# A change to a kernel

A Trainium2 kernel in raw Bass. Each change is traced through the code before it is run; then its result is given, and at the end why.

## The inputs

From the reference program:

~~~python
kernel_name = 'mk_conv_preact_d4_conv_nchw16_r4_758e38'
~~~

The reference program's inputs, by name, type and shape:

~~~text
x: float32 [8, 16, 128, 128]
L0_conv_weights: float32 [16, 16, 3, 3]
L0_conv_biases: float32 [16]
L2_conv_weight: float32 [16, 16, 3, 3]
L3_conv_K: float32 [3, 3, 16, 16]
~~~

## The kernel

This version passes the check below. Parts that the changes do not touch are left out, as marked.

~~~python
import copy
import concourse.bass as bass
import numpy as np
from concourse import mybir
from contextlib import ExitStack
B, C, H, W = 8, 16, 128, 128
G = 8
GC = C // G
EPS = 1e-5
TAPS = 3
WIN = 8
OUT_ROWS = WIN - TAPS + 1
NBLK = -(-H // OUT_ROWS)
LAST_ROW = H + 1 - WIN
OP = OUT_ROWS * C
FULL = (NBLK - 1) * OUT_ROWS
SPLIT_G = [(0, 4), (4, 4), (8, 4), (12, 4), (16, 4), (20, 2)]
NG = len(SPLIT_G)
WN = TAPS * OP
NMAT = 4
ROUNDS = C // (2 * NMAT)
NCHK = C // NMAT
STEPS = 5
K_IDENT = 0
K_SEL = K_IDENT + 128
K_RES = K_SEL + 128
K_TAP = K_RES + WN
K_HOT = K_TAP + TAPS * OUT_ROWS
K_EDGE = K_HOT + G
K_SHARE = K_EDGE + 4
K_ALL = K_SHARE + 4
def window_row(k):
    return OUT_ROWS * k - 1 if k < NBLK - 1 else LAST_ROW
# ... lines 34 to 52 left out
    for dy in range(TAPS):
# ... lines 54 to 62 left out
def at(per, b, n=0):
    return b * per + n
def wait(eng, sem, value):
    if isinstance(value, int) and value <= 0:
        return
    eng.wait_ge(sem, value)
def build(nc, x, w0, b0, w2, w3, consts, y, rows_dram):
    f32, f32r = mybir.dt.float32, mybir.dt.float32r
    ALU, ACT, AX = mybir.AluOpType, mybir.ActivationFunctionType, mybir.AxisListType
    ctx = ExitStack()
    with ctx:
        def sb(name, shape, dt=f32):
            return ctx.enter_context(nc.sbuf_tensor(name, shape, dt))
        def pb(name, shape):
            return ctx.enter_context(nc.psum_tensor(name, shape, f32))
        def sem(name):
            return ctx.enter_context(nc.semaphore(name))
# ... lines 80 to 84 left out
        tap_mask = cst[:, K_TAP:K_TAP + TAPS * OUT_ROWS].rearrange("p (d r) -> p d r", d=TAPS)
# ... lines 86 to 97 left out
        s_toep = sem("s_toep")
# ... lines 99 to 125 left out
        cA, cC = Conv("A", w0), Conv("C", w2)
        cD = Conv("D", w3, cA.d)
        cA1 = copy.copy(cA)
        cA1.win, cA1.d, cA1.out, cA1.w, cA1.scaled = cC.win, cC.d, cC.out, cC.w, cC.scaled
        cA1.col = sb("col_A1", [128, 16])
        cA1.mv = sb("mv_A1", [128, 2, 2])
        cA1.bn = sb("bn_A1", [128, NBLK // 3 + 1, 6])
        s_pad = sem("pad_C_ready")
        bias = sb("bias", [OP, 1])
        x1 = sb("x1", [H, C, W])
        x2 = sb("x2", [H, C, W])
        DN = sb("DN", [H, C, W])
# ... lines 138 to 142 left out
        R = [[sb(f"R{s}{j}", [128, NMAT, 128]) for j in range(2)] for s in range(2)]
        V = [sb(f"V{ch}", [128, NMAT, 128]) for ch in range(NCHK)]
        U = [sb(f"U{ch}", [128, NMAT, 128]) for ch in range(NCHK)]
# ... lines 146 to 157 left out
        s_x1 = sem("x1_rows_loaded")
        s_x1_pool = sem("x1_rows_0_loaded_by_pool")
        sB_bn, sB_sum, sB_ve, sB_sd, sB_ready = (sem(f"rows_B_{n}") for n in ("stat", "sum", "var", "sqrt", "ready"))
# ... lines 161 to 183 left out
        s_y = sem("y_stored")
        s_yrow = sem("y_last_row_stored")
        s_y_pool = sem("y_stored_by_pool")
        s_tail = [sem(f"last_win_D{p}_loaded") for p in range(3)]
        block = ctx.enter_context(nc.Block())
        SP_X, POOL_X = (0, 1, 2, 5), (3, 4)
        n_xs_sp = sum(SPLIT_G[g][1] for g in SP_X)
        n_x = NBLK - n_xs_sp
        n_x1 = NBLK
        POOL_ROWS = (1, 4)
        n_x1_pool = sum(SPLIT_G[g][1] for g in POOL_ROWS)
        def x1_moved(b):
            return at(16 * n_x1, b, -16 * n_x1_pool)
        n_xs = NCHK + 2
        n_x2 = NG + 1
        n_x3 = 5
        n_y = NBLK
        def load_x(eng, b, g):
            second = isinstance(b, int) and b == 1
            win = (cA1 if second else cA).win
            by_sp, by_pool = (s_xsp1, s_xpool1) if second else (s_xsp, cA.s_win)
            if second:
                eng.wait_ge(s_zero, 2)
            else:
                wait(eng, cA.s_dl, at(NG, b - 1, g + 1))
            k0, kn = SPLIT_G[g]
            for k in range(k0, k0 + kn):
                h0 = window_row(k)
                lo, hi = max(h0, 0), min(h0 + WIN, H)
                eng.dma_start(win[(lo - h0) * C:(hi - h0) * C, k, :],
                              x[bass.ds(b, 1), :, lo:hi, :].rearrange("b c h w -> (b h) c w"))\
                    .then_inc(by_sp if g in SP_X else by_pool, 16)
        def rows_from_windows(eng, b, g, done=s_x1):
            if g == 0:
                wait(eng, s_keep, at(1, b))
                wait(eng, s_U, at(NCHK, b - 1, 2))
            eng.wait_ge(cA.s_out, at(NG, b, g + 1))
            k0, kn = SPLIT_G[g]
            out = (cA1 if isinstance(b, int) and b == 1 else cA).out
            for k in range(k0, k0 + kn):
                if k < NBLK - 1:
                    eng.dma_start(x1[OUT_ROWS * k:OUT_ROWS * (k + 1), :, :], out[:, k, :])\
                        .then_inc(done, 16)
                else:
                    first = FULL - (LAST_ROW + 1)
                    eng.dma_start(x1[FULL:H, :, :], out[first * C:OP, k, :]).then_inc(s_x1, 16)
        def store_x2(sp, b, ch):
            if ch == 0:
                wait(sp, cC.s_win, at(16 * n_x2, b))
            sp.wait_ge(s_x2, at(NCHK, b, ch + 1))
            cs = slice(NMAT * ch, NMAT * (ch + 1))
            sp.dma_start(rows_dram[1:H + 1, cs, :], x2[:, cs, :]).then_inc(s_xs, 16)
        def store_x2_edges(sp, b):
            sp.wait_ge(s_x2, at(NCHK, b, NCHK))
            sp.dma_start(rows_dram[0:1, :, :], x2[H - 1:H, :, :]).then_inc(s_xs, 16)
            sp.dma_start(rows_dram[H + 1:H + 2, :, :], x2[0:1, :, :]).then_inc(s_xs, 16)
        def load_x2(sp, b, g):
            if g == 0:
                wait(sp, cC.s_dl, at(NG, b))
                if isinstance(b, int) and b == 0:
                    sp.wait_ge(cA.s_dl, 2 * NG)
                sp.wait_ge(s_xs, at(16 * n_xs, b, 16 * n_xs))
            k0, kn = SPLIT_G[g]
            regular = min(kn, NBLK - 1 - k0)
            def windows(first_row, n):
                return bass.AP(tensor=rows_dram.tensor, offset=rows_dram.offset + first_row * C * W,
                               ap=[[W, WIN * C], [OUT_ROWS * C * W, n], [1, W]])
            sp.dma_start(cC.win[:, k0:k0 + regular, :], windows(OUT_ROWS * k0, regular)).then_inc(cC.s_win, 16)
            if regular < kn:
                sp.dma_start(cC.win[:, NBLK - 1:NBLK, :], windows(LAST_ROW + 1, 1)).then_inc(cC.s_win, 16)
        def windows_from_windows(sp, b):
            sp.wait_ge(cC.s_out, at(NG, b, NG))
            wait(sp, cD.s_dl, at(NG, b))
            o, w, last = cC.out, cD.win, NBLK - 1
            above = window_row(last) - OUT_ROWS * (last - 1)
            below = OUT_ROWS * last - (LAST_ROW + 1)
            sp.dma_start(w[C:C + OP, :, :], o[:, :, :]).then_inc(cD.s_win, 16)
            sp.dma_start(w[0:C, 1:last, :], o[OP - C:OP, 0:last - 1, :]).then_inc(cD.s_win, 16)
            sp.dma_start(w[0:C, last, :], o[above * C:(above + 1) * C, last - 1, :]).then_inc(cD.s_win, 16)
            sp.dma_start(w[(WIN - 1) * C:, 0:last - 1, :], o[0:C, 1:last, :]).then_inc(cD.s_win, 16)
            sp.dma_start(w[(WIN - 1) * C:, last - 1, :], o[below * C:(below + 1) * C, last, :])\
                .then_inc(cD.s_win, 16)
        TAIL = [(0, 9, 3), (9, 18, 5), (18, NBLK, NG)]
        def windows_from_windows_last(sp):
            o, w, last = cC.out, cD.win, NBLK - 1
            wait(sp, cD.s_dl, at(NG, B - 1))
            for (k0, k1, groups), s in zip(TAIL, s_tail):
                sp.wait_ge(cC.s_out, at(NG, B - 1, groups))
                sp.dma_start(w[C:C + OP, k0:k1, :], o[:, k0:k1, :]).then_inc(s, 16)
                a0, a1 = max(k0, 1), min(k1, last)
                sp.dma_start(w[0:C, a0:a1, :], o[OP - C:OP, a0 - 1:a1 - 1, :]).then_inc(s, 16)
                b1 = min(k1, last - 1)
                sp.dma_start(w[(WIN - 1) * C:, k0:b1, :], o[0:C, k0 + 1:b1 + 1, :]).then_inc(s, 16)
            above = window_row(last) - OUT_ROWS * (last - 1)
            below = OUT_ROWS * last - (LAST_ROW + 1)
            sp.dma_start(w[0:C, last, :], o[above * C:(above + 1) * C, last - 1, :]).then_inc(s_tail[-1], 16)
            sp.dma_start(w[(WIN - 1) * C:, last - 1, :], o[below * C:(below + 1) * C, last, :])\
                .then_inc(s_tail[-1], 16)
        def store_y(sp, b, groups=range(NG), done=None):
            done = done or s_y
            def rows(lo, hi):
                return y[bass.ds(b, 1), :, lo:hi, :].rearrange("b c h w -> (b h) c w")
            wait(sp, s_ycol, at(1, b, 1))
            if 0 in groups:
                sp.dma_start(rows(H - 1, H), cC.out[OP - C:OP, NBLK - 1, :]).then_inc(s_yrow, 16)
            for g in groups:
                k0, kn = SPLIT_G[g]
                wait(sp, cD.s_out, at(NG, b, g + 1))
                for k in reversed(range(k0, k0 + kn)):
                    if k < NBLK - 1:
                        sp.dma_start(rows(OUT_ROWS * k, OUT_ROWS * (k + 1)), cD.out[:, k, :]).then_inc(done, 16)
                    else:
                        first = FULL - (LAST_ROW + 1)
                        sp.dma_start(rows(FULL, H - 1), cD.out[first * C:OP - C, k, :]).then_inc(done, 16)
        def newton(dve, link, inv, ve, sd, t1, t2):
            link(dve.reciprocal(t1, sd))
            link(dve.tensor_tensor(t2, t1, t1, ALU.mult))
            link(dve.tensor_tensor(t2, t2, ve, ALU.mult))
            link(dve.tensor_scalar(t2, t2, -0.5, 1.5, ALU.mult, ALU.add))
            link(dve.tensor_tensor(inv, t1, t2, ALU.mult))
        class Chain:
            def __init__(self, eng, s, per, b, done=0):
                self.eng, self.s, self.per, self.b, self.n = eng, s, per, b, done
            def __call__(self, ins):
                self.n += 1
                ins.then_inc(self.s, 1)
                self.eng.wait_ge(self.s, at(self.per, self.b, self.n))
        MEAN, NEG, VE, SD, T1, T2, INV, OUTB, DEV, ADD, SPARE, PART, SUM = 0, 1, 2, 3, 4, 5, 6, 7, 8, 10, 12, 13, 14
        def col(c, j, n=1, rows=128):
            return c.col[0:rows, j:j + n]
        NWIN_1, NWIN_2, NWIN_3 = 3, 8, 5
        NWIN = NWIN_1 + NWIN_2 + NWIN_3 + 2
        def is_tail(c, b):
            return c is cD and isinstance(b, int) and b == B - 1
        def shares(dve, link, c, b, main, last):
            rows, j = (OP, 2) if is_tail(c, b) else (128, 0)
            link(dve.tensor_tensor(col(c, PART, rows=rows), last, share[0:rows, j + 1:j + 2], ALU.mult))
            dve.scalar_tensor_tensor(col(c, SUM, rows=rows), main, share[0:rows, j:j + 1],
                                     col(c, PART, rows=rows), ALU.mult, ALU.add).then_inc(c.s_stat, 1)
        def win_stats_1(dve, c, b, *parts):
            n, last = (n_x3 if c is cD else n_x), NBLK // 3
            tail = is_tail(c, b)
            rows, src = (OP, cC.out) if tail else (128, c.win)
            for part in parts:
                turn = b if c is cD or (isinstance(b, int) and b == 0) else b - 1
                if c is cA1 and part < 2:
                    dve.wait_ge(*((s_xsp1, 16 * n_xs_sp), (s_xpool1, 16 * n))[part])
                elif c is cA and part == 0:
                    dve.wait_ge(s_xsp, at(16 * n_xs_sp, turn, 16 * n_xs_sp))
                elif not tail and c is not cA1 and part == (1 if c is cA else 0):
                    dve.wait_ge(c.s_win, at(16 * n, turn, 16 * n))
                for j in (range(3), range(3, 6), range(6, last))[part]:
                    if tail:
                        dve.wait_ge(cC.s_out, at(NG, b, (3 * j + 2) // SPLIT_G[0][1] + 1))
                    dve.bn_stats(c.bn[0:rows, j, :], src[:, 3 * j:3 * j + 3, :])
                if part == 2:
                    link = Chain(dve, c.s_chain, NWIN, b)
                    link(dve.bn_stats(c.bn[0:rows, last, :], src[:, NBLK - 1, :]))
                    dve.memset(col(c, SPARE), 0.0)
                    dve.bn_aggr(c.mv[0:rows, 0, :], c.bn[0:rows, 0:last, :])
                    link(dve.bn_aggr(c.mv[0:rows, 1, :], c.bn[0:rows, last, :]))
                    shares(dve, link, c, b, c.mv[0:rows, 0, 0:1], c.mv[0:rows, 1, 0:1])
                    assert link.n == NWIN_1
        def win_stats_2(dve, c, b):
            link = Chain(dve, c.s_chain, NWIN, b, NWIN_1)
            rows = OP if is_tail(c, b) else 128
            dve.wait_ge(c.s_sum, at(2, b, 1))
            link(dve.tensor_copy(col(c, MEAN), win_ps[:, 0:1]))
            dev2 = col(c, DEV, 2, rows=rows)
            link(dve.tensor_scalar(dev2, c.mv[0:rows, :, 0], col(c, MEAN, rows=rows), None, ALU.subtract))
            link(dve.tensor_tensor(dev2, dev2, dev2, ALU.mult))
            link(dve.tensor_tensor(dev2, dev2, c.mv[0:rows, :, 1], ALU.add))
            shares(dve, link, c, b, col(c, DEV, rows=rows), col(c, DEV + 1, rows=rows))
            if is_tail(c, b):
                dve.wait_ge(s_tail[0], 16 * 3)
                dve.wait_ge(s_tail[2], 16 * 5)
            link(dve.tensor_scalar(col(c, ADD, 2), edge_drop, col(c, MEAN), None, ALU.mult))
            link(dve.tensor_scalar(col(c, NEG), col(c, MEAN), -1.0, None, ALU.mult))
            dve.tensor_scalar(c.win[:, 0, :], c.win[:, 0, :], edge_keep[:, 0:1], col(c, ADD),
                              ALU.mult, ALU.add)
            if c is not cD:
                link(dve.tensor_tensor(col(c, OUTB, rows=OP), col(c, MEAN, rows=OP), bias[:, :], ALU.add))
            else:
                link(dve.tensor_copy(col(c, OUTB), col(c, MEAN)))
            dve.tensor_scalar(c.win[:, NBLK - 1, :], c.win[:, NBLK - 1, :], edge_keep[:, 1:2],
                              col(c, ADD + 1), ALU.mult, ALU.add).then_inc(c.s_fix, 1)
            assert link.n == NWIN_1 + NWIN_2
        def win_stats_3(dve, c, b):
            link = Chain(dve, c.s_chain, NWIN, b, NWIN_1 + NWIN_2)
            dve.wait_ge(c.s_sum, at(2, b, 2))
            dve.tensor_scalar(col(c, VE), win_ps[:, 1:2], EPS, None, ALU.add).then_inc(c.s_ve, 1)
            dve.wait_ge(c.s_sd, at(1, b, 1))
            newton(dve, link, col(c, INV), col(c, VE), col(c, SD), col(c, T1), col(c, T2))
        def win_weights(dve, c, b):
            conv_weights(dve, Chain(dve, c.s_chain, NWIN, b, NWIN - 2), c, b, col(c, INV))
        def conv_weights(dve, link, c, b, inv):
            if c is not cA1:
                wait(dve, c.s_acc, at(NG, b))
            if c is cC and isinstance(b, int) and b == 0:
                dve.wait_ge(cA.s_acc, 2 * NG)
            link(dve.scalar_tensor_tensor(c.scaled[:, :], c.base[:, :], inv, residual, ALU.mult, ALU.add))
            link(dve.tensor_copy(c.w[:, 0, :], c.scaled[:, :]))
            dve.tensor_tensor(c.w[:, 1, :], c.scaled[:, :], c.w[:, 0, :].bitcast(f32), ALU.subtract)\
                .then_inc(c.s_w, 1)
        def low_parts(dve, c, b, g):
            k0, kn = SPLIT_G[g]
            dve.wait_ge(c.s_dh, at(NG, b, g + 1))
            dve.scalar_tensor_tensor(c.d[:, 1, k0:k0 + kn, 1:W + 1], c.win[:, k0:k0 + kn, :], col(c, MEAN),
                                     c.d[:, 0, k0:k0 + kn, 1:W + 1].bitcast(f32),
                                     ALU.subtract, ALU.subtract).then_inc(c.s_dl, 1)
        def high_parts(act, c, b, g):
            k0, kn = SPLIT_G[g]
            if c is cD:
                if isinstance(b, int) and b + 2 >= B:
                    act.wait_ge(cA.s_acc, at(NG, B))
                else:
                    act.wait_ge(cA.s_acc, at(NG, b + 2, g + 1))
            if is_tail(c, b) and g == 0:
                act.wait_ge(s_tail[1], 16 * 3)
            if g == 0:
                act.wait_ge(c.s_fix, at(1, b, 1))
                if c is not cA1:
                    wait(act, c.s_acc, at(NG, b))
                if c is cC and isinstance(b, int) and b == 0:
                    act.wait_ge(cA.s_acc, 2 * NG)
                if c is cA:
                    wait(act, cD.s_acc, at(NG, b - 2))
                if c is cC:
                    act.wait_ge(c.s_win, at(16 * n_x2, b, 16 * n_x2))
            act.activation(c.d[:, 0, k0:k0 + kn, 1:W + 1], c.win[:, k0:k0 + kn, :], ACT.Identity,
                           bias=col(c, NEG)).then_inc(c.s_dh, 1)
        def win_mean(pe, c, b):
            rows = OP if is_tail(c, b) else 128
            pe.wait_ge(c.s_stat, at(2, b, 1))
            pe.matmul(win_ps[:, 0:1], same_group[0:rows, :], col(c, SUM, rows=rows), start=True, stop=True)\
                .then_inc(c.s_sum, 1)
        def win_var(pe, c, b):
            rows = OP if is_tail(c, b) else 128
            pe.wait_ge(c.s_stat, at(2, b, 2))
            pe.matmul(win_ps[:, 1:2], same_group[0:rows, :], col(c, SUM, rows=rows), start=True, stop=True)\
                .then_inc(c.s_sum, 1)
        NROW = 4 + 5
        def row_stats_1(dve, rows, s_bn, half):
            for g in range(half * G // 2, (half + 1) * G // 2):
                ins = dve.bn_stats(st[:, g, :], rows[:, GC * g:GC * (g + 1), :])
            if half == 1:
                ins.then_inc(s_bn, 1)
        def row_stats_2(dve, link, s_bn, s_sum, t, b):
            mean = t[:, 0, :]
            halves = st[:, :, :].rearrange("p g (a t) -> p (g a) t", t=3)
            dve.wait_ge(s_bn, at(2, b, 1))
            dve.wait_ge(s_sum, at(2, b, 1))
            link(dve.tensor_reduce(mean, row_ps[:, 0:2 * G].rearrange("p (g a) -> p g a", a=2), AX.X, ALU.add))
            d, sq = dev[:, 0, :], dev[:, 1, :]
            link(dve.tensor_tensor(d.rearrange("p (g a) -> p g a", a=2),
                                   halves[:, :, 1].rearrange("p (g a) -> p g a", a=2),
                                   mean.unsqueeze(2).broadcast_to([128, G, 2]), ALU.subtract))
            link(dve.scalar_tensor_tensor(sq, d, float(GC * W // 2), d, ALU.mult, ALU.mult))
            dve.tensor_tensor(sq, sq, halves[:, :, 2], ALU.add).then_inc(s_bn, 1)
        def row_stats_3(dve, link, s_sum, s_ve, t, b):
            dve.wait_ge(s_sum, at(2, b, 2))
            link(dve.tensor_reduce(t[:, 4, :], row_ps[:, 2 * G:4 * G].rearrange("p (g a) -> p g a", a=2),
                                   AX.X, ALU.add))
            dve.tensor_scalar(t[:, 2, :], t[:, 4, :], EPS, None, ALU.add).then_inc(s_ve, 1)
        def row_stats_4(dve, link, s_sd, t, b):
            dve.wait_ge(s_sd, at(1, b, 1))
            newton(dve, link, t[:, 1, :], t[:, 2, :], t[:, 3, :], t[:, 4, :], t[:, 5, :])
        def row_mean(pe, s_bn, s_sum, b):
            pe.wait_ge(s_bn, at(2, b, 1))
            pe.matmul(row_ps[:, 0:2 * G], ones_mean[:, :],
                      st[:, :, :].rearrange("p g (a t) -> p (g a) t", t=3)[:, :, 1],
                      start=True, stop=True).then_inc(s_sum, 1)
        def row_var(pe, s_bn, s_sum, b):
            pe.wait_ge(s_bn, at(2, b, 2))
            pe.matmul(row_ps[:, 2 * G:4 * G], ones_var[:, :], dev[:, 1, :], start=True, stop=True)\
                .then_inc(s_sum, 1)
        def conv_group(pe, c, b, g, prev, beside=False):
            k0, kn = SPLIT_G[g]
            if g == 0:
                pe.wait_ge(c.s_w, at(1, b, 1))
            pe.wait_ge(c.s_dl, at(NG, b, g + 1))
            if c is cC:
                pe.wait_ge(s_pad, at(NG, b, g + 1))
            if beside and g < 2:
                pe.wait_ge(s_V0, at(NCHK, b + 1, 2 + g + 1))
            elif g >= 2:
                pe.wait_ge(c.s_out, at(NG, b, g - 1))
            elif prev is not None:
                pe.wait_ge(prev[0].s_out, at(NG, prev[1], NG - 1 + g))
            n = 0
            for dx in range(TAPS):
                for wp, dp in ((0, 0), (0, 1), (1, 0)):
                    ins = pe.matmul(conv_ps[g % 2][0:OP, 0:kn, :], c.w[:, wp, dx * OP:(dx + 1) * OP],
                                    c.d[:, dp, k0:k0 + kn, dx:dx + W], start=n == 0, stop=n == 8)
                    n += 1
            ins.then_inc(c.s_acc, 1)
        def conv_out(act, c, b, g):
            k0, kn = SPLIT_G[g]
            act.wait_ge(c.s_acc, at(NG, b, g + 1))
            if g == 0:
                if c is cA:
                    wait(act, s_x1, x1_moved(b) if not isinstance(b, int) or b else 0)
                if c is cC and isinstance(b, int) and b == 0:
                    act.wait_ge(s_x1, x1_moved(2))
                if c is cC:
                    wait(act, cD.s_win, at(16 * n_x3, b))
                    wait(act, s_ycol, at(1, b))
                    wait(act, s_yrow, at(16, b))
                if c is cD:
                    wait(act, s_y, at(16 * n_y, b))
            wn = W - 1 if c is cD else W
            act.activation(c.out[:, k0:k0 + kn, 0:wn], conv_ps[g % 2][0:OP, 0:kn, 0:wn], ACT.Identity,
                           bias=col(c, OUTB, rows=OP)).then_inc(c.s_out, 1)
        def copy_column(pool, out, in_):
            p, *n = out.shape
            ones = ones_all[0:p, 0:int(np.prod(n))]
            if len(n) == 3:
                ones = ones.rearrange("p (a k o) -> p a k o", a=n[0], o=1)
            else:
                ones = ones.unsqueeze(2)
            return pool.tensor_tensor(out, in_, ones, ALU.mult)
        def y_column(pool, i):
            pool.wait_ge(cC.s_out, at(NG, i, NG))
            wait(pool, s_y, at(16 * n_y, i))
            copy_column(pool, cD.out[:, :, W - 1:W], cC.out[:, :, W - 1:W]).then_inc(s_ycol, 1)
        per_R = NCHK * (STEPS - 1)
        per_V = NCHK * (STEPS - 1)
        per_Vp = NCHK * STEPS
        T_ps = [V_ps[0], V_ps[1], conv_ps[0], conv_ps[1]]
        def n_R(r, k, s):
            return 2 * (STEPS - 1) * r + 2 * k + s + 1
        def n_Vp(r, k, s):
            return 2 * STEPS * r + 2 * k + s + 1
        def sp_cycle(sp, i, prev, nxt, nxt2):
            if prev:
                windows_from_windows(sp, i - 1)
            if nxt2:
                for g in SP_X:
                    load_x(sp, i + 2, g)
            store_x2(sp, i, 0)
            store_x2(sp, i, 1)
            if nxt:
                for g in range(NG):
                    rows_from_windows(sp, i + 1, g)
            store_x2(sp, i, 2)
            store_x2(sp, i, 3)
            store_x2_edges(sp, i)
            for g in range(NG):
                load_x2(sp, i, g)
            if prev:
                store_y(sp, i - 1)
        def pe_gram(pe, b, ch):
            s = ch % 2
            if ch >= 2:
                pe.wait_ge(s_R, at(per_R, b, n_R(0, STEPS - 2, s)))
            for m in range(NMAT):
                ins = pe.matmul(R_ps[s][:, m, :], DN[:, NMAT * ch + m, :], DN[:, NMAT * ch + m, :],
                                start=True, stop=True)
            ins.then_inc(s_Gr, 1)
        def pe_norms(pe, b, prev, nxt):
            wait(pe, s_x2, at(NCHK, b))
            for ch in range(NCHK):
# ... lines 546 to 548 left out
                if ch >= 2:
                    if isinstance(b, int) and b < 2:
                        pe.wait_ge(cA.s_out, at(NG, 1, NG + ch - 3))
                    else:
                        pe.wait_ge(cD.s_out, at(NG, b - 2, NG + ch - 3))
                for m in range(NMAT):
# ... lines 555 to 570 left out
        def pe_step(pe, b, r, k):
            for s in range(2):
# ... lines 573 to 591 left out
                ins.then_inc(s_Vp, 1)
        def pe_cycle(pe, i, prev, nxt, nxt2):
            pe_norms(pe, i, prev, nxt)
            if nxt and prev:
# ... lines 596 to 622 left out
        def pe_end(pe):
            i = B - 1
            for g in range(NG):
                conv_group(pe, cC, i, g, (cD, i - 1))
            win_mean(pe, cD, i)
            win_var(pe, cD, i)
            for g in range(NG):
                conv_group(pe, cD, i, g, (cC, i))
        def act_sqrt(act, s_ve, s_sd, out, in_, b):
            act.wait_ge(s_ve, at(1, b, 1))
            act.activation(out, in_, ACT.Sqrt).then_inc(s_sd, 1)
# ... lines 634 to 645 left out
        def act_step(act, b, r, k, s):
            act.wait_ge(s_Rp, at(per_R, b, n_R(r, k, s)))
            if k > 0:
                act.wait_ge(s_Vp, at(per_Vp, b, n_Vp(r, k - 1, s)))
            act.activation(R[s][(k + 1 + r) % 2][:, :, :], R_ps[s][:, :, :], ACT.Copy).then_inc(s_R, 1)
        def win_sqrt(act, c, b):
            act_sqrt(act, c.s_ve, c.s_sd, col(c, SD), col(c, VE), b)
        def keep_x1(act, b):
            wait(act, s_xs, at(16 * n_xs, b))
            c1 = NMAT * NCHK // 2
            act.activation(x2[:, c1:C, :], x1[:, c1:C, :], ACT.Copy).then_inc(s_keep, 1)
        def act_cycle(act, i, prev, nxt, nxt2):
            act_norms(act, i, prev, nxt)
            for k in range(STEPS - 1):
# ... lines 660 to 692 left out
        def act_end(act):
            i = B - 1
            for g in range(2, NG):
                high_parts(act, cC, i, g)
            for g in range(NG):
                conv_out(act, cC, i, g)
            win_sqrt(act, cD, i)
            for g in range(NG):
                high_parts(act, cD, i, g)
            for g in range(NG):
                conv_out(act, cD, i, g)
        NROW_B = NROW + 1
        perB = NROW_B + 5
        perRC = NROW + 7
        def dve_norms(dve, b, prev, nxt):
# ... lines 708 to 734 left out
            link(dve.tensor_tensor(scl[:, 2, :].rearrange("p (g a) -> p g a", a=GC),
                                   scl[:, 1, :].rearrange("p (g a) -> p g a", a=GC),
                                   tB[:, 4, :].unsqueeze(2).broadcast_to([128, G, GC]), ALU.mult))
            dve.tensor_scalar(scl[:, 3, :], scl[:, 2, :], -1.0, None, ALU.mult).then_inc(s_sc, 1)
            dve_R0(dve, b, 1)
        def dve_R0(dve, b, ch):
# ... lines 741 to 749 left out
        def dve_step(dve, b, r, k, s):
            ch = 2 * r + s
            dve.wait_ge(s_Vp, at(per_Vp, b, n_Vp(r, k, s)))
            if k == 0:
                dve.wait_ge(s_V0s, at(NCHK, b, ch + 1))
                if ch == 0:
                    dve.wait_ge(s_sc, at(1, b, 1))
                for m in range(NMAT):
                    ins = dve.scalar_tensor_tensor(V[ch][:, m, :], V_ps[s][:, m, :],
                                                   scl[:, 3, NMAT * ch + m:NMAT * ch + m + 1],
                                                   U[ch][:, m, :], ALU.mult, ALU.add)
                ins.then_inc(s_V, 1)
            elif k < STEPS - 1:
                dve.wait_ge(s_V, at(per_V, b, n_R(r, k - 1, s)))
                dve.tensor_tensor(V[ch][:, :, :], V_ps[s][:, :, :], V[ch][:, :, :], ALU.add).then_inc(s_V, 1)
            else:
                dve.wait_ge(s_U, at(NCHK, b, ch + 1))
                if ch == 0:
                    wait(dve, s_xs, at(16 * n_xs, b))
                dve.tensor_tensor(x2[:, NMAT * ch:NMAT * (ch + 1), :], V_ps[s][:, :, :],
                                  U[ch][:, :, :], ALU.add).then_inc(s_x2, 1)
        def dve_rows_C_mean(dve, link, b):
            row_stats_2(dve, link, sC_bn, sC_sum, tC, b)
            link(dve.tensor_tensor(pick[:, 0, :], tC[:, 0, :], onehot, ALU.mult))
            link(dve.tensor_reduce(col(cC, MEAN), pick[:, 0, :], AX.X, ALU.add))
            dve.tensor_scalar(col(cC, NEG), col(cC, MEAN), -1.0, None, ALU.mult).then_inc(cC.s_fix, 1)
            link(dve.tensor_copy(col(cC, OUTB), col(cC, MEAN)))
        def dve_rows_C_weights(dve, link, b):
            row_stats_4(dve, link, sC_sd, tC, b)
            link(dve.tensor_tensor(pick[:, 1, :], tC[:, 1, :], onehot, ALU.mult))
            link(dve.tensor_reduce(col(cC, INV), pick[:, 1, :], AX.X, ALU.add))
            conv_weights(dve, link, cC, b, col(cC, INV))
            assert link.n == perRC, link.n
        def dve_rows_B_end(dve, link, b):
            row_stats_4(dve, link, sB_sd, tB, b)
            link(dve.tensor_tensor(tB[:, 4, :], tB[:, 2, :], tB[:, 1, :], ALU.mult))
            assert link.n == NROW_B, link.n
        def dve_cycle(dve, i, prev, nxt, nxt2):
            dve_norms(dve, i, prev, nxt)
            if nxt and prev:
                low_parts(dve, cA, i + 1, 0)
                low_parts(dve, cA, i + 1, 1)
            for k in range(STEPS):
                for s in range(2):
                    dve_step(dve, i, 0, k, s)
                    if nxt and (k, s) == (0, 1) and prev:
                        win_stats_3(dve, cA, i + 1)
                    if nxt and (k, s) == (1, 0) and prev:
                        win_weights(dve, cA, i + 1)
                    if nxt and prev and (1, 1) <= (k, s) <= (3, 0):
                        low_parts(dve, cA, i + 1, 2 * k + s - 1)
                    if prev and (k, s) == (3, 1):
                        win_stats_1(dve, cD, i - 1, 0)
            if prev and nxt:
                win_stats_1(dve, cD, i - 1, 1, 2)
            dve_R0(dve, i, 2)
            dve_R0(dve, i, 3)
            if prev and nxt:
                win_stats_2(dve, cD, i - 1)
            if nxt2:
                win_stats_1(dve, cA, i + 2, 0)
            if prev and nxt:
                win_stats_3(dve, cD, i - 1)
                win_weights(dve, cD, i - 1)
            if not nxt:
                win_stats_1(dve, cD, i - 1, 1, 2)
            for k in range(STEPS):
                for s in range(2):
                    dve_step(dve, i, 1, k, s)
                    if nxt2 and (k, s) in ((0, 1), (1, 0)):
                        win_stats_1(dve, cA, i + 2, 1 + k)
                    if prev and nxt and (k, s) == (1, 1):
                        dve.wait_ge(s_x1, x1_moved(i + 2))
                        row_stats_1(dve, x1, sB_bn, 0)
                    if prev and nxt and (k, s) == (2, 0):
                        row_stats_1(dve, x1, sB_bn, 1)
                    if not nxt and (k, s) == (1, 0):
                        win_stats_2(dve, cD, i - 1)
                    if not nxt and (k, s) == (2, 1):
                        win_stats_3(dve, cD, i - 1)
                    if not nxt and (k, s) == (3, 0):
                        win_weights(dve, cD, i - 1)
                    if prev and (k, s) == (2, 1):
                        low_parts(dve, cD, i - 1, 0)
                    if prev and nxt and (k, s) == (3, 1):
                        link_B = Chain(dve, s_chainB, perB, i + 1)
                        row_stats_2(dve, link_B, sB_bn, sB_sum, tB, i + 1)
                    if prev and (k, s) == (3, 1):
                        low_parts(dve, cD, i - 1, 1)
                    if prev and (k, s) == (4, 0):
                        low_parts(dve, cD, i - 1, 2)
            if not prev:
                dve.wait_ge(s_x1, x1_moved(i + 2))
                row_stats_1(dve, x1, sB_bn, 0)
                row_stats_1(dve, x1, sB_bn, 1)
                link_B = Chain(dve, s_chainB, perB, i + 1)
                row_stats_2(dve, link_B, sB_bn, sB_sum, tB, i + 1)
                dve.wait_ge(sB_bn, at(2, i + 1, 2))
            dve.wait_ge(s_x2, at(NCHK, i, NCHK))
            row_stats_1(dve, x2, sC_bn, 0)
            if nxt:
                row_stats_3(dve, link_B, sB_sum, sB_ve, tB, i + 1)
            row_stats_1(dve, x2, sC_bn, 1)
            if prev:
                low_parts(dve, cD, i - 1, 3)
                low_parts(dve, cD, i - 1, 4)
            link = Chain(dve, s_chainC, perRC, i)
            dve_rows_C_mean(dve, link, i)
            if prev:
                low_parts(dve, cD, i - 1, 5)
            row_stats_3(dve, link, sC_sum, sC_ve, tC, i)
            if nxt:
                dve_rows_B_end(dve, link_B, i + 1)
            dve_rows_C_weights(dve, link, i)
            low_parts(dve, cC, i, 0)
            low_parts(dve, cC, i, 1)
        def dve_end(dve):
            for g in range(2, NG):
                low_parts(dve, cC, B - 1, g)
            win_stats_1(dve, cD, B - 1, 0, 1, 2)
            win_stats_2(dve, cD, B - 1)
# ... lines 871 to 874 left out
        def pool_DN(pool, b):
            pool.wait_ge(sB_bn, at(2, b, 2))
            wait(pool, s_Gr, at(NCHK, b))
            for ch in range(NCHK):
                gs = slice(ch * NMAT // GC, (ch + 1) * NMAT // GC)
                pool.tensor_tensor(
                    DN[:, NMAT * ch:NMAT * (ch + 1), :].rearrange("p (g a) w -> p g (a w)", a=GC),
                    x1[:, NMAT * ch:NMAT * (ch + 1), :].rearrange("p (g a) w -> p g (a w)", a=GC),
                    tB[:, 0, gs].unsqueeze(2).broadcast_to([128, NMAT // GC, GC * W]),
                    ALU.subtract).then_inc(s_DN, 1)
        def pool_pads(pool, b, *groups):
            for g in groups:
                k0, kn = SPLIT_G[g]
                pool.wait_ge(cC.s_dl, at(NG, b, g + 1))
                d = cC.d[:, :, k0:k0 + kn, :]
                copy_column(pool, d[:, :, :, 0:1], d[:, :, :, W:W + 1].bitcast(f32))
                copy_column(pool, d[:, :, :, W + 1:W + 2], d[:, :, :, 1:2].bitcast(f32)).then_inc(s_pad, 1)
        def pool_add(pool, b, ch):
            pool.wait_ge(s_V, at(per_V, b, n_R(ch // 2, STEPS - 2, ch % 2)))
            if ch == 2:
                pool.wait_ge(s_keep, at(1, b, 1))
            kept = x1 if ch < 2 else x2
            pool.tensor_tensor(U[ch][:, :, :], V[ch][:, :, :], kept[:, NMAT * ch:NMAT * (ch + 1), :],
                               ALU.add).then_inc(s_U, 1)
        def pool_cycle(pool, i, prev, nxt, nxt2):
            if prev:
                pool_pads(pool, i - 1, 2, 3, 4, 5)
            for ch in range(NCHK):
                pool.wait_ge(s_sc, at(1, i, 1))
                pool.tensor_tensor(U[ch][:, :, :], V[ch][:, :, :],
                                   scl[:, 2, NMAT * ch:NMAT * (ch + 1)].unsqueeze(2)
                                   .broadcast_to([128, NMAT, 128]), ALU.mult).then_inc(s_V0s, 1)
            if prev:
                y_column(pool, i - 1)
            pool_add(pool, i, 0)
            pool_add(pool, i, 1)
            if nxt2:
                for g in POOL_X:
                    load_x(pool, i + 2, g)
            pool_add(pool, i, 2)
            pool_add(pool, i, 3)
            if nxt:
                pool_DN(pool, i + 1)
            pool_pads(pool, i, 0, 1)
        def cycles(eng, cycle):
            cycle(eng, 0, False, True, True)
            cycle(eng, 1, True, True, True)
            with eng.Fori(2, B - 2) as i:
                cycle(eng, i, True, True, True)
            cycle(eng, B - 2, True, True, False)
            cycle(eng, B - 1, True, False, False)
        def load_taps(sp, c):
            sp.dma_start(c.compact[:, :, :, :].rearrange("p y x c -> p (y x c)"),
                         bass.AP(tensor=c.weights.tensor, offset=c.weights.offset,
                                 ap=[[0, WIN], [TAPS * TAPS * C, C], [1, TAPS * TAPS * C]]))\
                .then_inc(s_wld if c is cA else s_wrest, 16)
        @block.sync
        def _(sp):
            sp.dma_start(cst[:, :], consts).then_inc(s_cst, 16)
            load_taps(sp, cA)
            sp.wait_ge(s_zero, 1)
            for g in SP_X:
                load_x(sp, 0, g)
            load_taps(sp, cC)
            load_taps(sp, cD)
            sp.dma_start(bias[:, :], bass.AP(tensor=b0.tensor, offset=b0.offset,
                                             ap=[[0, OUT_ROWS], [1, C], [1, 1]])).then_inc(s_wrest, 16)
            for g in SP_X:
                load_x(sp, 1, g)
            for g in (0, 2, 3, 5):
                rows_from_windows(sp, 0, g)
            cycles(sp, sp_cycle)
            windows_from_windows_last(sp)
            store_y(sp, B - 1, (0, 2, 4, 5))
            sp.wait_ge(s_y, 16 * (n_y * B - SPLIT_G[1][1] - SPLIT_G[3][1]))
            sp.wait_ge(s_yrow, 16 * B)
        @block.gpsimd
        def _(pool):
            pool.wait_ge(s_zero, 1)
            for g in POOL_X:
                load_x(pool, 0, g)
            pool.memset(ones_mean[:, :], 1.0 / (GC * W)).then_inc(s_init, 1)
            pool.memset(ones_var[:, :], 1.0 / (GC * H * W)).then_inc(s_init, 1)
            pool.memset(ones_all[:, :], 1.0).then_inc(s_init, 1)
            for c in (cA, cA1):
                pool.memset(c.d[:, :, :, 0:1].bitcast(f32), 0.0).then_inc(s_init, 1)
                pool.memset(c.d[:, :, :, W + 1:W + 2].bitcast(f32), 0.0).then_inc(s_init, 1)
            for g in POOL_X:
                load_x(pool, 1, g)
            for g in POOL_ROWS:
                rows_from_windows(pool, 0, g, s_x1_pool)
            pool_DN(pool, 0)
            cycles(pool, pool_cycle)
            pool_pads(pool, B - 1, 2, 3, 4, 5)
            y_column(pool, B - 1)
            store_y(pool, B - 1, (1, 3), s_y_pool)
            pool.wait_ge(s_y_pool, 16 * (SPLIT_G[1][1] + SPLIT_G[3][1]))
        @block.scalar
        def _(act):
            win_sqrt(act, cA, 0)
            for g in range(NG):
                high_parts(act, cA, 0, g)
            for g in range(NG):
                conv_out(act, cA, 0, g)
                if g == 3:
                    high_parts(act, cA1, 1, 0)
                    high_parts(act, cA1, 1, 1)
                if g == 4:
                    win_sqrt(act, cA1, 1)
                    high_parts(act, cA1, 1, 2)
            for g in range(3, NG):
                high_parts(act, cA1, 1, g)
            for g in range(NG):
                conv_out(act, cA1, 1, g)
                if g == 3:
                    act_sqrt(act, sB_ve, sB_sd, tB[:, 3, :], tB[:, 2, :], 0)
            cycles(act, act_cycle)
            act_end(act)
        def first_conv(dve):
            win_stats_1(dve, cA, 0, 0, 1, 2)
            dve.wait_ge(s_wrest, 16 * 3)
            win_stats_2(dve, cA, 0)
            win_stats_3(dve, cA, 0)
            win_weights(dve, cA, 0)
            for g in range(NG):
                low_parts(dve, cA, 0, g)
            win_stats_1(dve, cA1, 1, 0, 1, 2)
            win_stats_2(dve, cA1, 1)
            low_parts(dve, cA1, 1, 0)
            low_parts(dve, cA1, 1, 1)
            win_stats_3(dve, cA1, 1)
            win_weights(dve, cA1, 1)
            for g in range(2, NG):
                low_parts(dve, cA1, 1, g)
        @block.vector
        def _(dve):
            for c in (cA, cA1, cD):
                dve.memset(c.win[:, 0, :], 0.0)
                dve.memset(c.win[:, NBLK - 1, :], 0.0).then_inc(s_zero, 1)
            dve.wait_ge(s_cst, 16)
            dve.wait_ge(s_wld, 16)
            n = 0
            for c in (cA, cC, cD):
                if c is cC:
                    first_conv(dve)
                base = c.base[:, :].rearrange("p (x r c) -> p x r c", x=TAPS, r=OUT_ROWS)
                tmp = c.scaled[:, :].rearrange("p (x r c) -> p x r c", x=TAPS, r=OUT_ROWS)
                for dy in range(TAPS):
                    dve.tensor_tensor(
                        base if dy == 0 else tmp,
                        c.compact[:, dy, :, :].unsqueeze(2).broadcast_to([128, TAPS, OUT_ROWS, C]),
                        tap_mask[:, dy, :].unsqueeze(1).unsqueeze(3).broadcast_to([128, TAPS, OUT_ROWS, C]),
                        ALU.mult).then_inc(s_toep, 1)
                    n += 1
                    dve.wait_ge(s_toep, n)
                    if dy:
                        dve.tensor_tensor(base, base, tmp, ALU.add).then_inc(s_toep, 1)
                        n += 1
                        dve.wait_ge(s_toep, n)
            dve.wait_ge(s_x1, x1_moved(1))
            dve.wait_ge(s_x1_pool, 16 * n_x1_pool)
            row_stats_1(dve, x1, sB_bn, 0)
            row_stats_1(dve, x1, sB_bn, 1)
            link = Chain(dve, s_chainB, perB, 0)
            row_stats_2(dve, link, sB_bn, sB_sum, tB, 0)
            row_stats_3(dve, link, sB_sum, sB_ve, tB, 0)
            dve_rows_B_end(dve, link, 0)
            cycles(dve, dve_cycle)
            dve_end(dve)
        @block.tensor
        def _(pe):
            pe.wait_ge(s_cst, 16)
            pe.wait_ge(s_init, 7)
            win_mean(pe, cA, 0)
            win_var(pe, cA, 0)
            for g in range(NG):
                conv_group(pe, cA, 0, g, None)
                if g == 3:
                    win_mean(pe, cA1, 1)
                if g == 4:
                    win_var(pe, cA1, 1)
            for g in range(NG):
                conv_group(pe, cA1, 1, g, (cA, 0))
                if g == 2:
                    row_mean(pe, sB_bn, sB_sum, 0)
                if g == 3:
                    row_var(pe, sB_bn, sB_sum, 0)
            cycles(pe, pe_cycle)
            pe_end(pe)
def kernel(x, L0_conv_weights, L0_conv_biases, L2_conv_weight, L3_conv_K):
    import concourse.bacc as bacc
    from concourse.bass_utils import run_bass_kernel_spmd
    def taps(w):
        return np.ascontiguousarray(w)
    arrays = {
        "x": np.ascontiguousarray(x),
        "w0": taps(np.transpose(np.asarray(L0_conv_weights), (1, 2, 3, 0))),
        "b0": np.ascontiguousarray(L0_conv_biases),
        "w2": taps(np.transpose(np.asarray(L2_conv_weight)[:, :, ::-1, ::-1], (1, 2, 3, 0))),
        "w3": taps(np.asarray(L3_conv_K).reshape(C, TAPS, TAPS, C)),
        "consts": shape_constants(),
    }
    nc = bacc.Bacc("TRN2", target_bir_lowering=False, num_devices=1)
    args = [nc.dram_tensor(n, a.shape, mybir.dt.from_np(a.dtype), kind="ExternalInput").ap()
            for n, a in arrays.items()]
    y = nc.dram_tensor("y", (B, C, H, W), mybir.dt.float32, kind="ExternalOutput").ap()
    rows_dram = nc.dram_tensor("rows_dram", (H + 2, C, W), mybir.dt.float32, kind="Internal").ap()
    build(nc, *args, y, rows_dram)
    r = run_bass_kernel_spmd(nc, [arrays], core_ids=[0])
    return r.results[0]["y"]
~~~

## The check

Each version is built for the chip and then run in the instruction-level simulator with its race detector on. The run must end, and the outputs must be finite and agree with the reference within bounds. A version can fail by a data race, a semaphore race, a deadlock, NaN or inf, wrong values, a read of memory that it has not written, or a refusal by the build. The simulator fills memory that was never written with NaN and refuses most reads of bytes that still belong to an earlier tile. The race detector takes semaphore waits and drains, with what follows from them, as order. Queue order serves between TensorE's matmuls and transposes, except in the row-tile case below; on another engine it does not order a compute instruction's write after an earlier compute instruction's read, whatever the distance. It also counts as data races, when nothing orders them, two engines on one PSUM bank and 32-partition quadrant, reads included; two matmuls from different row tiles of one tiling mode into one bank and quadrant; and two Pool instructions in which different Q7 cores both read or both write the same 16 partitions, the cores being counted from each operand's start partition. A wait on an engine's compute instruction covers its earlier compute instructions. Most reads of SBUF or PSUM bytes last written under another tensor's name are refused, padding included.

## Change 1, to the kernel above

~~~diff
--- before.py
+++ after.py
@@ -193,7 +193,7 @@
         POOL_ROWS = (1, 4)
         n_x1_pool = sum(SPLIT_G[g][1] for g in POOL_ROWS)
         def x1_moved(b):
-            return at(16 * n_x1, b, -16 * n_x1_pool)
+            return at(16 * n_x1, b, -16 * n_x1_pool * (1 if isinstance(b, int) and b == 1 else 2))
         n_xs = NCHK + 2
         n_x2 = NG + 1
         n_x3 = 5
@@ -213,8 +213,8 @@
                 eng.dma_start(win[(lo - h0) * C:(hi - h0) * C, k, :],
                               x[bass.ds(b, 1), :, lo:hi, :].rearrange("b c h w -> (b h) c w"))\
                     .then_inc(by_sp if g in SP_X else by_pool, 16)
-        def rows_from_windows(eng, b, g, done=s_x1):
-            if g == 0:
+        def rows_from_windows(eng, b, g, done=s_x1, first=0):
+            if g == first:
                 wait(eng, s_keep, at(1, b))
                 wait(eng, s_U, at(NCHK, b - 1, 2))
             eng.wait_ge(cA.s_out, at(NG, b, g + 1))
@@ -225,8 +225,8 @@
                     eng.dma_start(x1[OUT_ROWS * k:OUT_ROWS * (k + 1), :, :], out[:, k, :])\
                         .then_inc(done, 16)
                 else:
-                    first = FULL - (LAST_ROW + 1)
-                    eng.dma_start(x1[FULL:H, :, :], out[first * C:OP, k, :]).then_inc(s_x1, 16)
+                    first_row = FULL - (LAST_ROW + 1)
+                    eng.dma_start(x1[FULL:H, :, :], out[first_row * C:OP, k, :]).then_inc(s_x1, 16)
         def store_x2(sp, b, ch):
             if ch == 0:
                 wait(sp, cC.s_win, at(16 * n_x2, b))
@@ -485,6 +485,7 @@
                     wait(act, s_x1, x1_moved(b) if not isinstance(b, int) or b else 0)
                 if c is cC and isinstance(b, int) and b == 0:
                     act.wait_ge(s_x1, x1_moved(2))
+                    act.wait_ge(s_x1_pool, 2 * 16 * n_x1_pool)
                 if c is cC:
                     wait(act, cD.s_win, at(16 * n_x3, b))
                     wait(act, s_ycol, at(1, b))
@@ -517,14 +518,15 @@
         def sp_cycle(sp, i, prev, nxt, nxt2):
             if prev:
                 windows_from_windows(sp, i - 1)
-            if nxt2:
+            if prev and nxt2:
                 for g in SP_X:
                     load_x(sp, i + 2, g)
             store_x2(sp, i, 0)
             store_x2(sp, i, 1)
             if nxt:
                 for g in range(NG):
-                    rows_from_windows(sp, i + 1, g)
+                    if prev or g not in POOL_ROWS:
+                        rows_from_windows(sp, i + 1, g)
             store_x2(sp, i, 2)
             store_x2(sp, i, 3)
             store_x2_edges(sp, i)
@@ -784,6 +786,19 @@
             row_stats_4(dve, link, sB_sd, tB, b)
             link(dve.tensor_tensor(tB[:, 4, :], tB[:, 2, :], tB[:, 1, :], ALU.mult))
             assert link.n == NROW_B, link.n
+        def stationary(dve, c, dy):
+            base = c.base[:, :].rearrange("p (x r c) -> p x r c", x=TAPS, r=OUT_ROWS)
+            tmp = c.scaled[:, :].rearrange("p (x r c) -> p x r c", x=TAPS, r=OUT_ROWS)
+            n = (cA, cC, cD).index(c) * (2 * TAPS - 1) + (2 * dy if dy else 1)
+            dve.tensor_tensor(
+                tmp if dy else base,
+                c.compact[:, dy, :, :].unsqueeze(2).broadcast_to([128, TAPS, OUT_ROWS, C]),
+                tap_mask[:, dy, :].unsqueeze(1).unsqueeze(3).broadcast_to([128, TAPS, OUT_ROWS, C]),
+                ALU.mult).then_inc(s_toep, 1)
+            dve.wait_ge(s_toep, n)
+            if dy:
+                dve.tensor_tensor(base, base, tmp, ALU.add).then_inc(s_toep, 1)
+                dve.wait_ge(s_toep, n + 1)
         def dve_cycle(dve, i, prev, nxt, nxt2):
             dve_norms(dve, i, prev, nxt)
             if nxt and prev:
@@ -792,6 +807,9 @@
             for k in range(STEPS):
                 for s in range(2):
                     dve_step(dve, i, 0, k, s)
+                    if not prev and 1 <= k < 1 + TAPS:
+                        step = 2 * (k - 1) + s
+                        stationary(dve, (cC, cD)[step // TAPS], step % TAPS)
                     if nxt and (k, s) == (0, 1) and prev:
                         win_stats_3(dve, cA, i + 1)
                     if nxt and (k, s) == (1, 0) and prev:
@@ -818,6 +836,12 @@
                     dve_step(dve, i, 1, k, s)
                     if nxt2 and (k, s) in ((0, 1), (1, 0)):
                         win_stats_1(dve, cA, i + 2, 1 + k)
+                    if not prev and (k, s) == (3, 0):
+                        dve.wait_ge(s_x1, x1_moved(i + 2))
+                        dve.wait_ge(s_x1_pool, 2 * 16 * n_x1_pool)
+                        row_stats_1(dve, x1, sB_bn, 0)
+                    if not prev and (k, s) == (3, 1):
+                        row_stats_1(dve, x1, sB_bn, 1)
                     if prev and nxt and (k, s) == (1, 1):
                         dve.wait_ge(s_x1, x1_moved(i + 2))
                         row_stats_1(dve, x1, sB_bn, 0)
@@ -839,9 +863,6 @@
                     if prev and (k, s) == (4, 0):
                         low_parts(dve, cD, i - 1, 2)
             if not prev:
-                dve.wait_ge(s_x1, x1_moved(i + 2))
-                row_stats_1(dve, x1, sB_bn, 0)
-                row_stats_1(dve, x1, sB_bn, 1)
                 link_B = Chain(dve, s_chainB, perB, i + 1)
                 row_stats_2(dve, link_B, sB_bn, sB_sum, tB, i + 1)
                 dve.wait_ge(sB_bn, at(2, i + 1, 2))
@@ -908,7 +929,10 @@
                 y_column(pool, i - 1)
             pool_add(pool, i, 0)
             pool_add(pool, i, 1)
-            if nxt2:
+            if not prev:
+                for g in POOL_ROWS:
+                    rows_from_windows(pool, i + 1, g, s_x1_pool, POOL_ROWS[0])
+            elif nxt2:
                 for g in POOL_X:
                     load_x(pool, i + 2, g)
             pool_add(pool, i, 2)
@@ -943,6 +967,8 @@
                 load_x(sp, 1, g)
             for g in (0, 2, 3, 5):
                 rows_from_windows(sp, 0, g)
+            for g in SP_X:
+                load_x(sp, 2, g)
             cycles(sp, sp_cycle)
             windows_from_windows_last(sp)
             store_y(sp, B - 1, (0, 2, 4, 5))
@@ -964,6 +990,8 @@
             for g in POOL_ROWS:
                 rows_from_windows(pool, 0, g, s_x1_pool)
             pool_DN(pool, 0)
+            for g in POOL_X:
+                load_x(pool, 2, g)
             cycles(pool, pool_cycle)
             pool_pads(pool, B - 1, 2, 3, 4, 5)
             y_column(pool, B - 1)
@@ -977,20 +1005,20 @@
             for g in range(NG):
                 conv_out(act, cA, 0, g)
                 if g == 3:
+                    win_sqrt(act, cA1, 1)
                     high_parts(act, cA1, 1, 0)
                     high_parts(act, cA1, 1, 1)
                 if g == 4:
-                    win_sqrt(act, cA1, 1)
                     high_parts(act, cA1, 1, 2)
             for g in range(3, NG):
                 high_parts(act, cA1, 1, g)
             for g in range(NG):
                 conv_out(act, cA1, 1, g)
-                if g == 3:
+                if g == 5:
                     act_sqrt(act, sB_ve, sB_sd, tB[:, 3, :], tB[:, 2, :], 0)
             cycles(act, act_cycle)
             act_end(act)
-        def first_conv(dve):
+        def first_convs(dve):
             win_stats_1(dve, cA, 0, 0, 1, 2)
             dve.wait_ge(s_wrest, 16 * 3)
             win_stats_2(dve, cA, 0)
@@ -1000,11 +1028,9 @@
                 low_parts(dve, cA, 0, g)
             win_stats_1(dve, cA1, 1, 0, 1, 2)
             win_stats_2(dve, cA1, 1)
-            low_parts(dve, cA1, 1, 0)
-            low_parts(dve, cA1, 1, 1)
             win_stats_3(dve, cA1, 1)
             win_weights(dve, cA1, 1)
-            for g in range(2, NG):
+            for g in range(NG):
                 low_parts(dve, cA1, 1, g)
         @block.vector
         def _(dve):
@@ -1013,24 +1039,9 @@
                 dve.memset(c.win[:, NBLK - 1, :], 0.0).then_inc(s_zero, 1)
             dve.wait_ge(s_cst, 16)
             dve.wait_ge(s_wld, 16)
-            n = 0
-            for c in (cA, cC, cD):
-                if c is cC:
-                    first_conv(dve)
-                base = c.base[:, :].rearrange("p (x r c) -> p x r c", x=TAPS, r=OUT_ROWS)
-                tmp = c.scaled[:, :].rearrange("p (x r c) -> p x r c", x=TAPS, r=OUT_ROWS)
-                for dy in range(TAPS):
-                    dve.tensor_tensor(
-                        base if dy == 0 else tmp,
-                        c.compact[:, dy, :, :].unsqueeze(2).broadcast_to([128, TAPS, OUT_ROWS, C]),
-                        tap_mask[:, dy, :].unsqueeze(1).unsqueeze(3).broadcast_to([128, TAPS, OUT_ROWS, C]),
-                        ALU.mult).then_inc(s_toep, 1)
-                    n += 1
-                    dve.wait_ge(s_toep, n)
-                    if dy:
-                        dve.tensor_tensor(base, base, tmp, ALU.add).then_inc(s_toep, 1)
-                        n += 1
-                        dve.wait_ge(s_toep, n)
+            for dy in range(TAPS):
+                stationary(dve, cA, dy)
+            first_convs(dve)
             dve.wait_ge(s_x1, x1_moved(1))
             dve.wait_ge(s_x1_pool, 16 * n_x1_pool)
             row_stats_1(dve, x1, sB_bn, 0)
@@ -1049,16 +1060,15 @@
             win_var(pe, cA, 0)
             for g in range(NG):
                 conv_group(pe, cA, 0, g, None)
+                if g == 2:
+                    win_mean(pe, cA1, 1)
                 if g == 3:
-                    win_mean(pe, cA1, 1)
+                    win_var(pe, cA1, 1)
+            for g in range(NG):
+                conv_group(pe, cA1, 1, g, (cA, 0))
                 if g == 4:
-                    win_var(pe, cA1, 1)
-            for g in range(NG):
-                conv_group(pe, cA1, 1, g, (cA, 0))
-                if g == 2:
                     row_mean(pe, sB_bn, sB_sum, 0)
-                if g == 3:
-                    row_var(pe, sB_bn, sB_sum, 0)
+            row_var(pe, sB_bn, sB_sum, 0)
             cycles(pe, pe_cycle)
             pe_end(pe)
 def kernel(x, L0_conv_weights, L0_conv_biases, L2_conv_weight, L3_conv_K):
~~~

### Trace

1. Hunks in order.
 - `x1_moved`: subtracts one pool share for int b == 1, otherwise two; semaphore `s_x1`.
 - `rows_from_windows`: new `first` parameter chooses which group carries the waits; the local becomes `first_row`; `x1`.
 - `conv_out`: cC at b=0 adds a wait on `s_x1_pool` for 256.
 - `sp_cycle`: cycle 0 drops `load_x(sp, 2, g)` and groups 1 and 4 of the row moves.
 - `stationary`: new function; writes `base` and `scaled`, increments `s_toep`.
 - `dve_cycle`: cycle 0 runs `stationary` for cC and cD in round 0; row statistics of image 1 move to (3,0) and (3,1) of round 1.
 - `pool_cycle`: cycle 0 moves row groups 1 and 4 instead of loading image 2.
 - SP and Pool preludes: `load_x(.., 2, g)` moves here.
 - ACT prelude: `win_sqrt(cA1)` goes earlier, the B sqrt later.
 - `first_convs`: all low parts of cA1 follow its weights.
 - PE prelude: cA1's mean and var go one group earlier; `row_mean` and `row_var` go later.

2. Counts on `s_x1`. NBLK = 22, and groups 1 and 4 hold 8 windows. SP moves 4+4+4+2 = 14 for image 0 and the same 14 for image 1, then 22 per image. `x1_moved(1)` = 352-128 = 224 = 14*16. `x1_moved(2)` = 704-256 = 448 = 28*16. `x1_moved(3)` = 1056-256 = 800 = 50*16, and 28+22 = 50. The last, `x1_moved(8)` = 2816-256 = 2560, matches 14+14+6*22 = 160 moves. A loop register is not an int, so it takes the factor 2, which is right for every b from 2 up.

3. Counts on `s_x1_pool`. Image 0 gives 128, image 1 gives 256, and nothing adds later. Could image 1's increments satisfy DVE's 128 wait? Pool issues them after `pool_add(0,0)`, which waits for `s_V`; DVE makes that increment after passing `dve.wait_ge(s_x1_pool, 16 * n_x1_pool)`. The wait is therefore finished first.

4. Pool's overwrite of x1. At g=1 `if g == first` holds and Pool waits for `s_keep` >= 1 and `s_U` >= 2; g=4 follows in the same stream. Image 0's readers of x1 are DVE statistics, `pool_DN(0)`, `keep_x1` and `pool_add` 0 and 1. The first two precede Pool's adds (DVE through `sB_bn` >= 2, Pool's through the coverage of its own `s_U`), the third is `s_keep`, and the fourth is `s_U` itself. `pool_add` 2 and 3 read x2. SP's groups still wait at g == 0.

5. Source of those moves: b=1 selects `cA1.out`, which is cC.out, and `cA.s_out` must reach 6+2 = 8 and 6+5 = 11. cA1 is a copy and shares that semaphore. Who may overwrite cC.out too soon? Only `conv_out(cC, 0, 0)`, and ACT there now waits for both 448 and 256. cA.out, which image 2 rewrites, had its image-0 Pool reads completed before `s_U` could reach 2, on which SP's image-1 moves and hence 448 depend.

6. Readers of the new x1 rows. DVE at (3,0) waits for 448 on `s_x1` and 256 on `s_x1_pool`. `pool_DN(1)` waits for `sB_bn` >= 4, later in DVE's stream. `keep_x1(1)` waits for `s_xs` >= 96, fed by SP after `s_x2` reaches 4, and DVE makes that increment at (4,1) of round 1, after (3,0). Ordered.

7. Can DVE's earlier stop at (3,0) deadlock? SP's moves need `s_x2` >= 2, produced in round 0, plus `s_keep` and `s_U` 2. Pool's need `pool_add` 0 and 1, whose `s_V` also comes from round 0. The position of `keep_x1` in `act_cycle` is left out. In cycles with `prev` and `nxt`, DVE already stops on the same dependency at (1,1), earlier than (3,0), so the printed lines show no cycle here.

8. `st`, rewritten at (3,0). Its image-0 readers are PE `row_mean` and DVE's `row_stats_2`. DVE waited for `sB_sum` 1 for the former. The last halves read increments `sB_bn` to 2, PE's `row_var` waits for that, and `row_stats_3` waits for `sB_sum` 2. sC statistics overwrite `st` only after `row_stats_2` of image 1 and the wait `sB_bn` >= at(2,1,2) = 4. That wait stays in the `if not prev` block.

9. `stationary` counts. cA: 1, 2, 3, 4, 5. cC starts from 5: 6, 7, 8, 9, 10. cD: 11 to 15. Steps 0..5 at k=1..3 give cC dy 0,1,2 then cD dy 0,1,2, in counter order. `s_wrest` >= 48 in `first_convs` covers `compact`; `tap_mask` comes through `s_cst`.

10. cC.scaled is also `cA1.scaled`. The last reader is the final `tensor_tensor` of `conv_weights(cA1)`, which increments `s_w`, and queue order alone would not order a later DVE write. PE waits for `s_w` 2 at cA1's group 0, then runs `row_mean`, and DVE waits for its `sB_sum`. The write at step 1 of cycle 0 is therefore ordered. Outside `stationary`, cC.base is first read by `conv_weights(cC,0)` at the end of cycle 0, cD.base in cycle 1, both after the `s_toep` waits. The Conv constructor is left out; no printed line gives these buffers another owner.

11. Image 2's early load. `load_x` waits for `cA.s_dl` >= 6+g+1, so image 0's six low parts, and through `s_dh` its high parts, are done with cA.win. For g=5 SP waits for 12, which needs cA1's loads already issued and nothing later from SP. Pool waits for 10 and 11 after `pool_DN(0)`. `win_stats_1(cA, 2)` expects `s_xsp` 448 and `s_win` 256, both unchanged by the move.

12. Prelude cycle. PE after group 2 of image 0 waits for `s_stat` 3; DVE reaches it after image 0's low parts, which need only ACT's high parts, issued before any `conv_out`. PE after group 3 issues `win_var`; ACT's `win_sqrt` follows `conv_out` 3, needing `s_acc` 4, already given by group 3. DVE then passes `s_sd` 2, does the weights and waits for `s_dh`, which ACT issues after the sqrt. No cycle forms.

13. PSUM in that prelude. DVE's reads of both `win_ps` columns for image 0 precede `s_stat` 3; the copy of cA1's column 0 precedes `s_stat` 4, which gates `win_var`. No two engines meet in the bank.

14. `row_mean` after cA1's group 4 needs image-0 rows, hence `cA.s_out` 6, given before cA1's outputs. ACT's B sqrt after `conv_out` 5 waits for `sB_ve`, made after `row_var`; PE has by then issued all groups. It closes.

15. No fault is found. The riskiest new access is Pool's image-1 moves out of cC.out, closed by `act.wait_ge(s_x1_pool, 2 * 16 * n_x1_pool)`; the residual doubt is the unseen `act_cycle`. The forecast is a pass.

Verdict before the run: it passes the check (chance of passing: 86 in 100).

### Result

The version passed the check.

## Why change 1 passed

A near version deadlocked:

~~~text
DeadlockException: Deadlock detected!
simulate(): machine quiescent with 42 timeline(s) still parked — deadlock:
  core 0 I-1239: parked on SemWait { wait: SyncWait { sync_type: semaphore, id: 175, ant_name: Some("R_product"), wait_mode: sem_ge_imm, wait_value: Some(8), wait_reg: None }, receive_overhead_ns: 4 }
  core 0 I-127: parked on SemWait { wait: SyncWait { sync_type: semaphore, id: 182, ant_name: Some("x2_ready"), wait_mode: sem_ge_imm, wait_value: Some(1), wait_reg: None }, receive_overhead_ns: 0 }
[cut]
~~~

From that version to this one:

~~~diff
--- before.py
+++ after.py
@@ -808,6 +808,7 @@
                 for s in range(2):
                     dve_step(dve, i, 0, k, s)
-                    if not prev and 1 <= k <= TAPS:
-                        stationary(dve, (cC, cD)[s], k - 1)
+                    if not prev and 1 <= k < 1 + TAPS:
+                        step = 2 * (k - 1) + s
+                        stationary(dve, (cC, cD)[step // TAPS], step % TAPS)
                     if nxt and (k, s) == (0, 1) and prev:
                         win_stats_3(dve, cA, i + 1)
~~~

The place most likely to break is the fixed count in `stationary`: `n = (cA, cC, cD).index(c) * (2 * TAPS - 1) + (2 * dy if dy else 1)`. Each wait is on a running total, so the calls must come in the order the formula assumes: cA reaches 1 to 5, cC 6 to 10, cD 11 to 15. The lines `step = 2 * (k - 1) + s` and `(cC, cD)[step // TAPS], step % TAPS` give cC dy 0, 1, 2 and then cD dy 0, 1, 2, in that order.

The near version called `stationary(dve, (cC, cD)[s], k - 1)`. At (k, s) = (1, 0), cC dy 0 takes the count from 5 to 6 and waits for 6. At (1, 1), cD dy 0 takes it to 7 and waits for 11. Only DVE's own later instructions add to `s_toep`, so it stays parked.

The printed message does not show that wait. It shows waits on `R_product` >= 8 and on `x2_ready` >= 1. The latter is likely `s_x2` in `store_x2`, whose increment comes only from DVE's step at k = 4. Those are likely waiters downstream of the stuck DVE. The rule comes from the code: a wait needs increments that precede it or come from another stream.

On a chip. No chip run of this version is shown, and a pass in the simulator leaves that open.

The trace in hindsight. The forecast was right. Step 9 decided it: it recounts `s_toep` as 1 to 5, 6 to 10 and 11 to 15 and finds the calls "in counter order", which is exactly what the near version lacks. Recounts agree: 28 moves give 448, 50 give 800, 160 give 2560, and the Pool share is 128 per image. Step 7 left the position of `keep_x1` in the unprinted `act_cycle` open, and step 10 the unprinted Conv constructor; the pass settles both for the simulator.

To carry over. When running-counter waits become a helper with a count fixed by formula, list the calls in issue order and check that each waited total is reached by the increments already issued, since an interleaved order can park the engine on its own later work.
